# A change to a kernel

A Trainium2 kernel in Tile. Each change is traced through the code before it is run; then its result is given, and at the end why.

## The inputs

From the reference program:

~~~python
kernel_name = 'mk_adj_ffn_d2_adj_256_032f1b'
~~~

The reference program's inputs, by name, type and shape:

~~~text
x: float32 [128, 64, 256]
adj: int32 [128, 64, 64]
L0_gnn_W: float32 [256, 256]
L0_gnn_a: float32 [512, 1]
L0_ffn_router_w: float32 [8, 256]
L0_ffn_w1: float32 [8, 256, 256]
L0_ffn_b1: float32 [8, 256]
L0_ffn_w2: float32 [8, 256, 256]
L0_ffn_b2: float32 [8, 256]
L1_gnn_W: float32 [256, 256]
L1_gnn_a: float32 [512, 1]
L1_ffn_Wg: float32 [256, 8]
L1_ffn_bg: float32 [8]
L1_ffn_bias: float32 [8]
L1_ffn_W1: float32 [8, 256, 512]
L1_ffn_b1: float32 [8, 512]
L1_ffn_W2: float32 [8, 512, 256]
L1_ffn_b2: float32 [8, 256]
~~~

## The kernel

This version passes the check below.

~~~python
from contextlib import ExitStack
import concourse.bass as bass
import concourse.tile as tile
from concourse import mybir
from concourse.masks import make_identity, make_upper_triangular
from concourse._compat import with_exitstack
F32 = mybir.dt.float32
I32 = mybir.dt.int32
AF = mybir.ActivationFunctionType
ALU = mybir.AluOpType
AX = mybir.AxisListType
SP = mybir.EngineType.SP
ORDERED = {SP, mybir.EngineType.PE, mybir.EngineType.DVE, mybir.EngineType.Activation}
P = 128
NG = 64
D = 256
KD = D // P
E = 8
TT = 4
TB = TT * P
NEG_BIG = 9000000000000000.0
LN_EPS = 1e-5
ALPHA = 0.2
SL = 256
ST = SL // P
ROW = [D + 2, D + 4]
META = D
@with_exitstack
def adj_ffn_kernel(
    ctx: ExitStack,
    tc: tile.TileContext,
    x: bass.AP,
    adj: bass.AP,
    gnn_w: list,
    gnn_a: list,
    router: list,
    w1: list,
    b1: list,
    w2: list,
    b2: list,
    bg: bass.AP,
    gbias: bass.AP,
    out: bass.AP,
):
    nc = tc.nc
    N = x.shape[0]
    NT = N // P
    NB = N // TB
    CUT = NB // 2 + 2
    CAP = N + 2 * SL
    SB = 2 * TB // SL
    LAG = 2
    SF = SB * LAG + E - 1
    KS = (2 * LAG + 2) * SB // 2
    HC = [w.shape[2] // P for w in w1]
    O2 = [KD * h * P for h in HC]
    OB2 = [o + h * D for o, h in zip(O2, HC)]
    OB1 = [o + D for o in OB2]
    WC = [o + h for o, h in zip(OB1, HC)]
    const = ctx.enter_context(tc.tile_pool(name="const", bufs=1))
    work = ctx.enter_context(tc.tile_pool(name="work", bufs=3))
    small = ctx.enter_context(tc.tile_pool(name="small", bufs=2))
    slot = ctx.enter_context(tc.tile_pool(name="slot", bufs=2))
    ps_c = ctx.enter_context(tc.tile_pool(name="ps_c", bufs=2, space=bass.MemoryType.PSUM))
    ps_s = ctx.enter_context(tc.tile_pool(name="ps_s", bufs=1, space=bass.MemoryType.PSUM))
    x_t = x.rearrange("(b t p) d -> b p t d", t=TT, p=P)
    adj_t = adj.rearrange("(b t p) j -> b p t j", t=TT, p=P)
    out_t = out.rearrange("(b t p) d -> b p t d", t=TT, p=P)
    def dram(name, shape):
        return nc.dram_tensor(name, shape, F32, kind="Internal").ap()
    lists = [dram(f"lists{l}", (E * CAP + E * SL, ROW[l])) for l in range(2)]
    bcat = [dram(f"bcat{l}", (E, P, D + HC[l])) for l in range(2)]
    mid = dram("mid", (N, D))
    res = [dram(f"res{i}", (2 * N, D)) for i in range(2)]
    mid_t = mid.rearrange("(b t p) d -> b p t d", t=TT, p=P)
    res_t = [r.rearrange("(b t p k) d -> b p t (k d)", t=TT, p=P, k=2) for r in res]
    sums_t = [mid_t, out_t]
    def part(b):
        return int(b >= CUT)
    ident = const.tile([P, P], F32, name="ident")
    make_identity(nc, ident)
    imod = const.tile([P, NG], F32, name="imod")
    nc.gpsimd.tensor_tensor(imod, ident[:, 0:NG], ident[:, NG : 2 * NG], ALU.add)
    same = const.tile([P, P], F32, name="same")
    nc.gpsimd.memset(same, 0.0)
    for g in range(2):
        r = slice(g * NG, (g + 1) * NG)
        nc.gpsimd.memset(same[r, r], 1.0)
    before = const.tile([P, P], F32, name="before")
    make_upper_triangular(nc, before, 1.0, diag=False)
    ones = const.tile([P, P], F32, name="ones")
    nc.gpsimd.memset(ones, 1.0)
    nhalf = const.tile([P, TT], F32, name="nhalf")
    nc.gpsimd.memset(nhalf, -0.5)
    order = const.tile([P, E], F32, name="order")
    eidx = const.tile([P, E + 1], F32, name="eidx")
    start = const.tile([P, E], F32, name="start")
    upto = const.tile([P, E, E], F32, name="upto")
    nc.gpsimd.memset(upto, 0.0)
    for e in range(E):
        nc.gpsimd.memset(order[:, e : e + 1], float(E - e))
        nc.gpsimd.memset(eidx[:, e : e + 1], float(e))
        nc.gpsimd.memset(start[:, e : e + 1], float(e * CAP))
        nc.gpsimd.memset(upto[:, e, 0 : e + 1], 1.0)
    nc.gpsimd.memset(eidx[:, E : E + 1], float(E))
    def counted(name, shape, pattern, base, mult):
        ti = work.tile(shape, I32, tag="adj", name=f"{name}_i")
        nc.gpsimd.iota(ti, pattern=pattern, base=base, channel_multiplier=mult)
        t = const.tile(shape, F32, name=name)
        nc.vector.tensor_copy(t, ti)
        return t
    token2 = counted("token2", [P, NT], [[2 * P, NT]], 0, 2)
    token = counted("token", [P, NT], [[P, NT]], 0, 1)
    place = counted("place", [P, ST], [[P, ST]], 0, 1)
    places = counted("places", [P, SL], [[1, SL]], 0, 0)
    steps = counted("steps", [P, KS], [[SL, KS]], 0, 0)
    snum = counted("snum", [P, SF], [[1, SF]], 0, 0)
    pad = const.tile([P, ST, ROW[1]], F32, name="pad")
    nc.gpsimd.memset(pad, 0.0)
    nc.gpsimd.memset(pad[:, :, META : META + 1], float(2 * N))
    nc.gpsimd.memset(pad[:, :, META + 1 : META + 2], -1.0)
    pT_bd = [const.tile([P, TT, P], F32, name=f"pT_bd{i}") for i in range(3)]
    for t in pT_bd:
        nc.gpsimd.memset(t, 0.0)
    gw = []
    for l in range(2):
        gw.append(const.tile([P, KD, D + 2], F32, name=f"gw{l}"))
        av = const.tile([P, KD, 2], F32, name=f"av{l}")
        nc.sync.dma_start(
            out=gw[l][:, :, 0:D], in_=gnn_w[l].rearrange("(k p) f -> p k f", p=P)
        )
        nc.sync.dma_start(out=av, in_=gnn_a[l])
        wt = work.tile([P, KD, D], F32, tag="xt", name=f"wt{l}", bufs=2)
        for o in range(KD):
            pt = ps_c.tile([P, D], F32, tag="a", name=f"pwt{l}_{o}")
            for k in range(KD):
                nc.tensor.transpose(
                    pt[:, k * P : (k + 1) * P], gw[l][:, k, o * P : (o + 1) * P], ident
                )
            nc.vector.tensor_copy(wt[:, o, :], pt)
        for k in range(KD):
            pa = ps_c.tile([P, 2], F32, tag="a", name=f"pa{l}_{k}")
            for o in range(KD):
                nc.tensor.matmul(
                    pa,
                    lhsT=wt[:, o, k * P : (k + 1) * P],
                    rhs=av[:, o, :],
                    start=(o == 0),
                    stop=(o == KD - 1),
                )
            nc.vector.tensor_copy(gw[l][:, k, D : D + 2], pa)
    rw = []
    for l in range(2):
        t = const.tile([P, KD, E], F32, name=f"rw{l}")
        nc.sync.dma_start(out=t, in_=router[l].rearrange("(k p) e -> p k e", p=P))
        rw.append(t)
    gb2 = const.tile([P, 2, E], F32, name="gb2")
    nc.sync.dma_start(out=gb2[:, 0, :], in_=bg.partition_broadcast(P))
    nc.sync.dma_start(out=gb2[:, 1, :], in_=gbias.partition_broadcast(P))
    def gather_biases(l):
        tb = work.tile([P, E, D + HC[l]], F32, tag="yb", name=f"tb{l}", bufs=2)
        nc.sync.dma_start(
            out=tb[:, :, 0:D],
            in_=b2[l].rearrange("e d -> (e d)").partition_broadcast(P).rearrange(
                "p (e d) -> p e d", e=E
            ),
        )
        nc.sync.dma_start(out=tb[:, :, D : D + HC[l]], in_=b1[l])
        if l == 0:
            nc.vector.tensor_scalar(tb[:, :, 0:D], tb[:, :, 0:D], -2.0, None, ALU.add)
        return tb
    def put_biases(l, tb):
        nc.sync.dma_start(out=bcat[l].rearrange("e p d -> p e d"), in_=tb)
    def ln_stats(xb, name):
        st = small.tile([P, TT, 6], F32, tag="st", name=f"st_{name}")
        mv = small.tile([P, TT, 2], F32, tag="mv", name=f"mv_{name}", bufs=4)
        for t in range(TT):
            nc.vector.bn_stats(st[:, t, :], xb[:, t, :])
            nc.vector.bn_aggr(mv[:, t, :], st[:, t, :])
        ve = small.tile([P, TT], F32, tag="ve", name=f"ve_{name}")
        nc.vector.tensor_scalar(ve, mv[:, :, 1], LN_EPS, None, ALU.add)
        rs = small.tile([P, TT], F32, tag="rs", name=f"rs_{name}", bufs=4)
        nc.gpsimd.tensor_tensor(rs, ve, nhalf, ALU.pow)
        return mv, rs
    def ln_apply(xb, stats, outs, name):
        mv, rs = stats
        nb = small.tile([P, TT], F32, tag="nb", name=f"nb_{name}", bufs=4)
        nc.vector.scalar_tensor_tensor(nb, mv[:, :, 0], -1.0, rs, ALU.mult, ALU.mult)
        for t in range(TT):
            nc.scalar.activation(
                outs(t), xb[:, t, :], AF.Identity, bias=nb[:, t : t + 1], scale=rs[:, t : t + 1]
            )
        return nb
    def transposed(src, tag, ptag, name):
        xt = work.tile([P, KD, TB], F32, tag=tag, name=f"xt_{name}", bufs=2)
        for k in range(KD):
            pt = ps_c.tile([P, TB], F32, tag=ptag, name=f"pt_{name}_{k}")
            for t in range(TT):
                nc.tensor.transpose(
                    pt[:, t * P : (t + 1) * P], src[:, t, k * P : (k + 1) * P], ident
                )
            if k % 2 == 0:
                nc.vector.tensor_copy(xt[:, k, :], pt)
            else:
                nc.scalar.copy(xt[:, k, :], pt)
        return xt
    def attend(l, b, blk):
        name = f"g{l}_{b}"
        xs, yb, ai = blk["in"]
        if l > 0:
            for t in range(TT):
                for k in range(2):
                    nc.vector.scalar_tensor_tensor(
                        xs[:, t, :],
                        yb[:, t, k * D : (k + 1) * D],
                        cs[:, b * TT + t, k : k + 1],
                        xs[:, t, :],
                        ALU.mult,
                        ALU.add,
                    )
        yield
        stats = ln_stats(xs, name)
        m = work.tile([P, TT, NG], F32, tag="cap", name=f"cap_{name}")
        nc.gpsimd.tensor_scalar(m, ai, 0.0, -NEG_BIG, ALU.is_le, ALU.mult)
        yield
        xn = work.tile([P, TT, D], F32, tag="xn", name=f"xn_{name}", bufs=2)
        ln_apply(xs, stats, lambda t: xn[:, t, :], name)
        yield
        xt = transposed(xn, "xt", "a", name)
        yield
        wh = work.tile([P, TT, D + 2], F32, tag="wh", name=f"wh_{name}")
        for t in range(TT):
            pw = ps_c.tile([P, D + 2], F32, tag="a", name=f"pw_{name}_{t}")
            for k in range(KD):
                nc.tensor.matmul(
                    pw,
                    lhsT=xt[:, k, t * P : (t + 1) * P],
                    rhs=gw[l][:, k, :],
                    start=(k == 0),
                    stop=(k == KD - 1),
                )
            nc.scalar.copy(wh[:, t, :], pw)
        yield
        sm2 = work.tile([P, TT, NG], F32, tag="sm2", name=f"sm2_{name}")
        nc.vector.tensor_tensor(
            sm2,
            imod.unsqueeze(1).to_broadcast([P, TT, NG]),
            wh[:, :, D + 1 : D + 2].to_broadcast([P, TT, NG]),
            ALU.mult,
        )
        yield
        pe = ps_c.tile([P, TT, NG], F32, tag="a", name=f"pe_{name}")
        nc.tensor.matmul(pe, lhsT=same, rhs=sm2, start=True, stop=False)
        nc.tensor.matmul(
            pe,
            lhsT=ident,
            rhs=wh[:, :, D : D + 1].to_broadcast([P, TT, NG]),
            start=False,
            stop=True,
        )
        ee = work.tile([P, TT, NG], F32, tag="ee", name=f"ee_{name}")
        if l == 1:
            nc.scalar.copy(ee, pe)
            nc.vector.scalar_tensor_tensor(ee, ee, ALPHA, ee, ALU.mult, ALU.max)
            nc.vector.tensor_tensor(ee, ee, m, ALU.add)
        else:
            nc.vector.tensor_tensor(ee, pe, m, ALU.add)
        mx = small.tile([P, TT], F32, tag="emx", name=f"emx_{name}")
        nc.vector.tensor_reduce(mx, ee, AX.X, ALU.max, negate=True)
        sm = small.tile([P, TT], F32, tag="esm", name=f"esm_{name}")
        for t in range(TT):
            nc.scalar.activation(
                ee[:, t, :], ee[:, t, :], AF.Exp, bias=mx[:, t : t + 1],
                accum_out=sm[:, t : t + 1],
            )
        yield
        rc = small.tile([P, TT], F32, tag="erc", name=f"erc_{name}")
        nc.vector.reciprocal(rc, sm)
        nc.vector.tensor_tensor(ee, ee, rc.unsqueeze(2).to_broadcast([P, TT, NG]), ALU.mult)
        yield
        pp = ps_c.tile([NG, TT, P], F32, tag="a", name=f"pp_{name}")
        for t in range(TT):
            nc.tensor.transpose(pp[:, t, :], ee[:, t, :], ident)
        pT = pT_bd[(NB * l + b + l) % 3]
        nc.vector.tensor_copy(pT[0:NG, :, 0:NG], pp[:, :, 0:NG])
        nc.scalar.copy(pT[NG:P, :, NG:P], pp[:, :, NG:P])
        yield
        po, ex = [], []
        for h in range(TT // 2):
            po.append(ps_c.tile([P, 2, D], F32, tag="a", name=f"po_{name}_{h}"))
            for j in range(2):
                nc.tensor.matmul(
                    po[h][:, j, :],
                    lhsT=pT[:, 2 * h + j, :],
                    rhs=wh[:, 2 * h + j, 0:D],
                    start=True,
                    stop=True,
                )
            ex.append(work.tile([P, 2, D], F32, tag="ex", name=f"ex_{name}_{h}"))
            nc.scalar.activation(ex[h], po[h], AF.Exp)
        yield
        xb = work.tile([P, TT, D], F32, tag="xb", name=f"xb_{name}")
        blk["xb"] = xb
        rs = [slice(2 * h, 2 * h + 2) for h in range(TT // 2)]
        for h, r in enumerate(rs):
            nc.vector.scalar_tensor_tensor(xb[:, r, :], po[h], 0.0, xs[:, r, :], ALU.max, ALU.add)
        yield
        for h, r in enumerate(rs):
            nc.vector.scalar_tensor_tensor(
                xb[:, r, :], ex[h], 1.0, xb[:, r, :], ALU.min, ALU.add
            )
    def largest(lg, name):
        mx = small.tile([P, TT], F32, tag="mx", name=f"mx_{name}", bufs=4)
        nc.vector.tensor_reduce(mx, lg, AX.X, ALU.max)
        eq = small.tile([P, TT, E], F32, tag="eq", name=f"eq_{name}")
        nc.vector.tensor_tensor(
            eq, lg, mx.unsqueeze(2).to_broadcast([P, TT, E]), ALU.is_equal
        )
        nc.vector.tensor_tensor(
            eq, eq, order.unsqueeze(1).to_broadcast([P, TT, E]), ALU.mult
        )
        mo = small.tile([P, TT], F32, tag="mo", name=f"mo_{name}", bufs=4)
        nc.vector.tensor_reduce(mo, eq, AX.X, ALU.max)
        oh = small.tile([P, TT, E], F32, tag="oh", name=f"oh_{name}", bufs=4)
        nc.vector.tensor_tensor(
            oh, eq, mo.unsqueeze(2).to_broadcast([P, TT, E]), ALU.is_equal
        )
        return mx, mo, oh
    cs = const.tile([P, NT, 2], F32, name="cs")
    base = [start, start]
    done = [None, None]
    written = [[], []]
    filled = [[], []]
    summed = []
    def unordered(group, ins, keep=()):
        tc.declare_no_dep(
            ins.ins, group=group, keep=[i.ins for i in keep], reason="different rows"
        )
        tc.add_to_no_dep_group(group, ins.ins)
    def route(l, b, blk):
        name = f"r{l}_{b}"
        xb = blk["xb"]
        stats = ln_stats(xb, name)
        yield
        tn = work.tile([P, TT, ROW[1]], F32, tag="tn", name=f"tn_{name}")
        nb = ln_apply(xb, stats, lambda t: tn[:, t, 0:D], name)
        if l == 0:
            rs1 = small.tile([P, TT], F32, tag="rs1", name=f"rs1_{name}")
            nc.vector.tensor_scalar(rs1, stats[1], 1.0, None, ALU.add)
        yield
        tT = transposed(tn, "tT", "r", name)
        yield
        pl = ps_c.tile([P, TT, E], F32, tag="r", name=f"pl_{name}")
        for t in range(TT):
            for k in range(KD):
                nc.tensor.matmul(
                    pl[:, t, :],
                    lhsT=tT[:, k, t * P : (t + 1) * P],
                    rhs=rw[l][:, k, :],
                    start=(k == 0),
                    stop=(k == KD - 1),
                )
        lg = small.tile([P, TT, E], F32, tag="lg", name=f"lg_{name}")
        if l == 0:
            nc.vector.tensor_copy(lg, pl)
        else:
            nc.vector.tensor_tensor(lg, pl, gb2[:, 0:1, :].to_broadcast([P, TT, E]), ALU.add)
            nc.vector.tensor_tensor(lg, lg, gb2[:, 1:2, :].to_broadcast([P, TT, E]), ALU.add)
        m1, o1, oh1 = largest(lg, f"{name}a")
        if l == 0:
            for t in range(TT):
                nc.scalar.activation(
                    xb[:, t, :], xb[:, t, :], AF.Identity, bias=nb[:, t : t + 1],
                    scale=rs1[:, t : t + 1],
                )
        ins = nc.gpsimd.dma_start(out=sums_t[l][b], in_=xb)
        if l == 1:
            unordered("sums", ins)
            summed.append(ins)
        yield
        l2 = small.tile([P, TT, E], F32, tag="l2", name=f"l2_{name}")
        nc.vector.scalar_tensor_tensor(l2, oh1, -1e30, lg, ALU.mult, ALU.add)
        m2, o2, oh2 = largest(l2, f"{name}b")
        mm = small.tile([P, TT, E], F32, tag="mm", name=f"mm_{name}")
        nc.vector.tensor_tensor(mm, oh1, oh2, ALU.add)
        q = small.tile([P, TT], F32, tag="q", name=f"q_{name}")
        nc.vector.tensor_tensor(q, m2, m1, ALU.subtract)
        yield
        nc.scalar.activation(q, q, AF.Exp)
        yield
        r = slice(b * TT, (b + 1) * TT)
        c1 = small.tile([P, TT], F32, tag="c1", name=f"c1_{name}")
        nc.vector.tensor_scalar(c1, q, 1.0, None, ALU.add)
        nc.vector.tensor_scalar(
            tn[:, :, META + 1 : META + 2], o1.unsqueeze(2), -1.0, float(E), ALU.mult, ALU.add
        )
        if l == 0:
            nc.vector.tensor_copy(tn[:, :, META : META + 1], token2[:, r].unsqueeze(2))
            w1st, w2nd, less = cs[:, r, 0:1], cs[:, r, 1:2], 0.0
        else:
            nc.vector.tensor_copy(tn[:, :, META : META + 1], token[:, r].unsqueeze(2))
            w1st, w2nd, less = tn[:, :, META + 2 : META + 3], tn[:, :, META + 3 : META + 4], 1.0
        nc.vector.reciprocal(w1st, c1.unsqueeze(2))
        nc.vector.scalar_tensor_tensor(
            w2nd, q.unsqueeze(2), less, w1st, ALU.subtract, ALU.mult
        )
        yield
        pn = ps_c.tile([P, 2, TT * E], F32, tag="r", name=f"pn_{name}")
        mf = mm.rearrange("p t e -> p (t e)")
        nc.tensor.matmul(pn[:, 0, :], lhsT=before, rhs=mf, start=True, stop=True)
        nc.tensor.matmul(pn[:, 1, :], lhsT=ones, rhs=mf, start=True, stop=True)
        at = small.tile([P, TT + 1, E], F32, tag="at", name=f"at_{name}", bufs=3)
        nc.vector.tensor_copy(at[:, 0, :], base[l])
        for t in range(TT):
            nc.vector.tensor_tensor(
                at[:, t + 1, :], at[:, t, :], pn[:, 1, t * E : (t + 1) * E], ALU.add
            )
        base[l] = at[:, TT, :]
        ps = small.tile([P, TT, E], F32, tag="ps", name=f"ps_{name}")
        nc.vector.tensor_tensor(
            ps, pn[:, 0, :].rearrange("p (t e) -> p t e", e=E), at[:, 0:TT, :], ALU.add
        )
        pos = small.tile([P, 2, TT], F32, tag="pos", name=f"pos_{name}")
        for k, oh in enumerate((oh1, oh2)):
            nc.vector.tensor_tensor(oh, oh, ps, ALU.mult)
            nc.vector.tensor_reduce(pos[:, k, :], oh, AX.X, ALU.add)
        ix = small.tile([P, 2, TT], I32, tag="ix", name=f"ix_{name}")
        nc.vector.tensor_copy(ix, pos)
        yield
        wr = []
        for t in range(TT):
            for k in range(2):
                ins = nc.gpsimd.indirect_dma_start(
                    out=lists[l],
                    out_offset=bass.IndirectOffsetOnAxis(ap=ix[:, k, t : t + 1], axis=0),
                    in_=tn[:, t, 0 : ROW[l]],
                    in_offset=None,
                )
                unordered(f"lists{l}", ins, keep=filled[l])
                wr.append(ins)
        written[l].append(wr)
        yield
        if b - (CUT if b >= CUT and l == 0 else 0) >= LAG:
            slots.take(l, b, SB, plan(l, f"p{l}_{b}", SB, False))
        if b == NB - 1 or (l == 0 and b == CUT - 1):
            fill_up(l, b)
            slots.take(l, b, SF, plan(l, f"p{l}_{b}r", SF, True), True)
    def fill_up(l, b):
        bi = small.tile([P, E], I32, tag="bi", name=f"bi{l}_{b}")
        nc.vector.tensor_copy(bi, base[l])
        wr = []
        for e in range(E):
            r = nc.values_load(
                bi[0:1, e : e + 1], engines=[SP], min_val=0, max_val=E * CAP - SL,
                skip_runtime_bounds_check_because="a list ends within its room",
            )
            ins = nc.sync.dma_start(
                out=lists[l][bass.ds(r, SL), :].rearrange("(t p) d -> p t d", p=P),
                in_=pad[:, :, 0 : ROW[l]],
            )
            unordered(f"lists{l}", ins)
            wr.append(ins)
        written[l].append(wr)
        filled[l].extend(wr)
    def plan(l, name, n, last):
        if done[l] is None:
            du = small.tile([P, E + 1], F32, tag="du", name=f"du_{name}", bufs=3)
            nc.vector.tensor_scalar(du, eidx, float(CAP // SL), None, ALU.mult)
            done[l] = du
        lf = small.tile([P, E], F32, tag="lf", name=f"lf_{name}")
        nc.vector.scalar_tensor_tensor(lf, done[l][:, 0:E], -float(SL), base[l], ALU.mult, ALU.add)
        gt = small.tile([P, E, KS], F32, tag="gt", name=f"gt_{name}")
        if not last:
            nc.vector.tensor_scalar(lf, lf, float(SL - 1), None, ALU.subtract)
        nc.vector.tensor_tensor(
            gt,
            lf.unsqueeze(2).to_broadcast([P, E, KS]),
            steps.unsqueeze(1).to_broadcast([P, E, KS]),
            ALU.is_gt,
        )
        ns = small.tile([P, E], F32, tag="ns", name=f"ns_{name}")
        nc.vector.tensor_reduce(ns, gt, AX.X, ALU.add)
        cu = small.tile([P, E, E], F32, tag="cu", name=f"cu_{name}")
        nc.vector.tensor_tensor(cu, upto, ns.unsqueeze(1).to_broadcast([P, E, E]), ALU.mult)
        cum = small.tile([P, E], F32, tag="cum", name=f"cum_{name}")
        nc.vector.tensor_reduce(cum, cu, AX.X, ALU.add)
        ge = small.tile([P, SF, E + 1], F32, tag="ge", name=f"ge_{name}")
        nc.vector.tensor_tensor(
            ge[:, 0:n, 0:E],
            cum.unsqueeze(1).to_broadcast([P, n, E]),
            snum[:, 0:n].unsqueeze(2).to_broadcast([P, n, E]),
            ALU.is_le,
        )
        es = small.tile([P, SF], F32, tag="es", name=f"es_{name}", bufs=5)
        nc.vector.tensor_reduce(es[:, 0:n], ge[:, 0:n, 0:E], AX.X, ALU.add)
        pv = small.tile([P, E + 1], F32, tag="pv", name=f"pv_{name}")
        nc.vector.tensor_tensor(pv[:, 0:E], cum, ns, ALU.subtract)
        nc.vector.tensor_scalar(pv[:, E : E + 1], eidx[:, 0:1], float(SB * LAG), None, ALU.add)
        w = small.tile([P, E + 1], F32, tag="w", name=f"w_{name}")
        nc.vector.tensor_tensor(w, done[l], pv, ALU.subtract)
        nc.vector.tensor_tensor(
            ge[:, 0:n, :],
            eidx.unsqueeze(1).to_broadcast([P, n, E + 1]),
            es[:, 0:n].unsqueeze(2).to_broadcast([P, n, E + 1]),
            ALU.is_equal,
        )
        nc.vector.tensor_tensor(
            ge[:, 0:n, :], ge[:, 0:n, :], w.unsqueeze(1).to_broadcast([P, n, E + 1]), ALU.mult
        )
        us = small.tile([P, SF], F32, tag="us", name=f"us_{name}")
        nc.vector.tensor_reduce(us[:, 0:n], ge[:, 0:n, :], AX.X, ALU.add)
        tab = small.tile([P, 2, SF], I32, tag="tab", name=f"tab_{name}", bufs=5)
        nc.vector.tensor_tensor(tab[:, 0, 0:n], us[:, 0:n], snum[:, 0:n], ALU.add)
        nc.vector.tensor_scalar(tab[:, 1, 0:n], es[:, 0:n], float(E - 1), None, ALU.min)
        if last:
            tk = ns
        else:
            tk = small.tile([P, E], F32, tag="tk", name=f"tk_{name}")
            nc.vector.tensor_scalar(tk, pv[:, 0:E], -1.0, float(n), ALU.mult, ALU.add)
            nc.vector.scalar_tensor_tensor(tk, tk, 0.0, ns, ALU.max, ALU.min)
        du = small.tile([P, E + 1], F32, tag="du", name=f"du2_{name}", bufs=3)
        nc.vector.tensor_copy(du[:, E : E + 1], done[l][:, E : E + 1])
        nc.vector.tensor_tensor(du[:, 0:E], done[l][:, 0:E], tk, ALU.add)
        done[l] = du
        if last:
            at = small.tile([P, E], F32, tag="bu", name=f"bu_{name}")
            nc.vector.tensor_scalar(at, du[:, 0:E], float(SL), None, ALU.mult)
            base[l] = at
        return es, tab, sum(written[l], [])
    def fetch(l, name, s, tab, filled):
        u = nc.values_load(
            tab[0:1, 0, s : s + 1], engines=[SP], min_val=0, max_val=(E * CAP + E * SL) // SL - 1,
            skip_runtime_bounds_check_because="the plan's units are within the lists",
        )
        xg = slot.tile([P, ST, ROW[1]], F32, tag="xg", name=f"xg_{name}", bufs=8)
        ins = nc.sync.dma_start(
            out=xg[:, :, 0 : ROW[l]],
            in_=lists[l][bass.ds(u * SL, SL), :].rearrange("(t p) d -> p t d", p=P),
        )
        unordered(f"lists{l}", ins, keep=filled)
        return xg
    class Slots:
        def __init__(self):
            self.all = []
            self.nf = self.nw = self.nx = self.nh = self.ny = 0
            self.limit = 0
            self.ready = None
            self.last = []
        def take(self, l, b, n, plan, rest=False):
            es, tab, ins = plan
            for s in range(n):
                self.all.append(
                    {"l": l, "s": s, "es": es, "tab": tab, "filled": ins,
                     "part": part(b), "sums": list(summed), "rest": rest}
                )
        def fetch(self):
            self.limit = self.nf
            while self.nf < min(len(self.all), self.ny + 8):
                sl = self.all[self.nf]
                sl["xg"] = fetch(sl["l"], f"s{self.nf}", sl["s"], sl["tab"], sl["filled"])
                self.nf += 1
        def weights(self):
            k = self.nw
            self.nw += 1
            sl = self.all[k]
            l = sl["l"]
            e = nc.values_load(
                sl["tab"][0:1, 1, sl["s"] : sl["s"] + 1], engines=[SP], min_val=0, max_val=E - 1,
                skip_runtime_bounds_check_because="the plan's experts are below E",
            )
            wc = slot.tile([P, WC[l]], F32, tag="wc", name=f"wc_s{k}", bufs=4)
            nc.sync.dma_start(
                out=wc[:, 0 : O2[l]].rearrange("p (k f) -> p k f", k=KD),
                in_=w1[l][bass.ds(e, 1), :, :].rearrange("o (k p) f -> p (o k) f", p=P),
            )
            nc.sync.dma_start(
                out=wc[:, O2[l] : OB2[l]].rearrange("p (k f) -> p k f", k=HC[l]),
                in_=w2[l][bass.ds(e, 1), :, :].rearrange("o (k p) f -> p (o k) f", p=P),
            )
            nc.sync.dma_start(
                out=wc[:, OB2[l] : WC[l]],
                in_=bcat[l][bass.ds(e, 1), :, :].rearrange("o p f -> (o p) f"),
            )
            sl["wc"] = wc
        def ahead(self):
            while self.nw < min(self.ny + 4, len(self.all)):
                self.weights()
        def x(self):
            k = self.nx
            if k == min(self.limit, self.nf) or k > self.nh:
                return
            self.nx += 1
            sl = self.all[k]
            self.ahead()
            xg = sl["xg"]
            px = ps_s.tile([P, KD, SL], F32, tag="px", name=f"px_s{k}")
            for c in range(KD):
                for t in range(ST):
                    nc.tensor.transpose(
                        px[:, c, t * P : (t + 1) * P], xg[:, t, c * P : (c + 1) * P], ident
                    )
            xT = slot.tile([P, KD, SL], F32, tag="xT", name=f"xT_s{k}")
            nc.vector.tensor_copy(xT, px)
            to = slot.tile([P, ST], I32, tag="to", name=f"to_s{k}", bufs=8)
            other = xg[:, :, META + 1], sl["es"][:, sl["s"] : sl["s"] + 1]
            if sl["l"] == 0:
                nc.vector.scalar_tensor_tensor(
                    to, *other, xg[:, :, META], ALU.not_equal, ALU.add
                )
            else:
                if sl["rest"]:
                    free = slot.tile([P, ST], F32, tag="free", name=f"free_s{k}")
                    nc.vector.tensor_tensor(free, xg[:, :, META], place, ALU.subtract)
                    le = slot.tile([P, ST, SL], F32, tag="le", name=f"le_s{k}", bufs=1)
                    for t in range(ST):
                        nc.vector.tensor_scalar(
                            le[:, t, :], places, free[:, t : t + 1], None, ALU.is_ge
                        )
                    sl["le"] = le
                else:
                    nc.vector.tensor_copy(to, xg[:, :, META])
                cf = slot.tile([P, ST], F32, tag="cf", name=f"cf_s{k}", bufs=6)
                nc.vector.scalar_tensor_tensor(
                    cf, *other, xg[:, :, META + 3], ALU.not_equal, ALU.mult
                )
                nc.vector.tensor_tensor(cf, cf, xg[:, :, META + 2], ALU.add)
                sl["cf"] = cf
            sl["xT"], sl["to"] = xT, to
        def spare(self, k):
            sl = self.all[k]
            at = sl["xg"][:, :, META]
            le = sl["le"]
            pu = ps_c.tile([P, ST], F32, tag="r", name=f"pu_s{k}")
            for u in range(ST):
                for t in range(ST):
                    nc.tensor.matmul(
                        pu[:, u : u + 1],
                        lhsT=le[:, t, u * P : (u + 1) * P],
                        rhs=ones[:, 0:1],
                        start=(t == 0),
                        stop=(t == ST - 1),
                    )
            ix = slot.tile([P, ST], F32, tag="ix", name=f"ix_s{k}")
            nc.vector.scalar_tensor_tensor(ix, place, -2.0 * N, pu, ALU.add, ALU.add)
            nc.vector.scalar_tensor_tensor(ix, at, 2.0 * N, ix, ALU.is_equal, ALU.mult)
            nc.vector.tensor_tensor(sl["to"], ix, at, ALU.add)
        def h(self):
            k = self.nh
            self.weighted()
            if k == self.nx or k == self.ny + 2:
                return
            self.nh += 1
            sl = self.all[k]
            l = sl["l"]
            wc, xT = sl["wc"], sl["xT"]
            hT = slot.tile([P, HC[l], SL], F32, tag="hT", name=f"hT_s{k}")
            for f in range(0, HC[l], 2):
                ph = ps_s.tile([P, 2, SL], F32, tag="ph", name=f"ph_s{k}_{f}", bufs=2)
                for j in range(2):
                    for c in range(KD):
                        o = c * HC[l] * P + (f + j) * P
                        nc.tensor.matmul(
                            ph[:, j, :],
                            lhsT=wc[:, o : o + P],
                            rhs=xT[:, c, :],
                            start=(c == 0),
                            stop=(c == KD - 1),
                        )
                for j in range(2):
                    nc.scalar.activation(
                        hT[:, f + j, :], ph[:, j, :], AF.Gelu if l == 0 else AF.Relu,
                        bias=wc[:, OB1[l] + f + j : OB1[l] + f + j + 1],
                    )
            sl["hT"] = hT
            if l == 1 and sl["rest"]:
                self.spare(k)
        def y(self):
            k = self.ny
            self.weighted()
            if k == self.nh:
                return
            self.ny += 1
            sl = self.all[k]
            l = sl["l"]
            wc, hT = sl["wc"], sl["hT"]
            py = ps_s.tile([P, ST, D], F32, tag="py", name=f"py_s{k}")
            for t in range(ST):
                for f in range(HC[l]):
                    nc.tensor.matmul(
                        py[:, t, :],
                        lhsT=hT[:, f, t * P : (t + 1) * P],
                        rhs=wc[:, O2[l] + f * D : O2[l] + (f + 1) * D],
                        start=(f == 0),
                        stop=(f == HC[l] - 1),
                    )
            ys = slot.tile([P, ST, D], F32, tag="ys", name=f"ys_s{k}", bufs=4)
            nc.vector.tensor_tensor(
                ys, py, wc[:, OB2[l] : OB1[l]].unsqueeze(1).to_broadcast([P, ST, D]), ALU.add
            )
            sl["ys"] = ys
            for t in range(ST):
                if l == 0:
                    ins = nc.gpsimd.indirect_dma_start(
                        out=res[sl["part"]],
                        out_offset=self.row(sl, t),
                        in_=ys[:, t, :],
                        in_offset=None,
                        bounds_check=2 * N - 1,
                        oob_is_err=False,
                    )
                    unordered(f"res{sl['part']}", ins)
            if l == 1:
                self.ready = k
            self.ahead()
        def row(self, sl, t):
            return bass.IndirectOffsetOnAxis(ap=sl["to"][:, t : t + 1], axis=0)
        def weighted(self):
            k = self.ready
            if k is None:
                return
            self.ready = None
            sl = self.all[k]
            ys, cf = sl["ys"], sl["cf"]
            now = []
            for t in range(ST):
                nc.scalar.activation(
                    ys[:, t, :], ys[:, t, :], AF.Identity, scale=cf[:, t : t + 1]
                )
                ins = nc.gpsimd.indirect_dma_start(
                    out=out,
                    out_offset=self.row(sl, t),
                    in_=ys[:, t, :],
                    in_offset=None,
                    compute_op=ALU.add,
                )
                unordered("sums", ins, keep=self.last + sl["sums"])
                now.append(ins)
            self.last = now
    def load_block(l, b):
        xs = work.tile([P, TT, D], F32, tag="xs", name=f"xs{l}_{b}")
        yb = None
        nc.sync.dma_start(out=xs, in_=(mid_t if l else x_t)[b])
        if l:
            yb = work.tile([P, TT, 2 * D], F32, tag="yb", name=f"yb{l}_{b}", bufs=2)
            nc.sync.dma_start(out=yb, in_=res_t[part(b)][b])
        ai = work.tile([P, TT, NG], I32, tag="adj", name=f"adj{l}_{b}")
        nc.sync.dma_start(out=ai, in_=adj_t[b])
        return xs, yb, ai
    def rest_of_lists(l):
        for e in range(E):
            r = E * CAP + e * SL
            nc.sync.dma_start(
                out=lists[l][r : r + SL, :].rearrange("(t p) d -> p t d", p=P),
                in_=pad[:, :, 0 : ROW[l]],
            )
    tb0 = gather_biases(0)
    ctx.enter_context(tc.manual_schedule(engines=ORDERED))
    slots = Slots()
    blks = [{"l": 0, "b": b} for b in range(NB)] + [{}] + [{"l": 1, "b": b} for b in range(NB)]
    def there(i):
        return 0 <= i < len(blks) and blks[i]
    def load(i):
        if there(i):
            k = blks[i]
            if k["l"]:
                assert all(s["l"] or s["part"] != part(k["b"]) for s in slots.all[slots.ny :])
            k["in"] = load_block(k["l"], k["b"])
            k["a"] = attend(k["l"], k["b"], k)
    def a(i, n=1):
        if there(i):
            for _ in range(n):
                next(blks[i]["a"], None)
    def r(i, n=1):
        if there(i):
            k = blks[i]
            if "r" not in k:
                k["r"] = route(k["l"], k["b"], k)
            for _ in range(n):
                next(k["r"], None)
    h, y, x = slots.h, slots.y, slots.x
    load(0)
    load(1)
    put_biases(0, tb0)
    load(2)
    a(0, 3)
    a(1, 2)
    for t in range(-1, len(blks)):
        n = t + 1
        more = slots.nf - slots.ny > SB or len(slots.all) - slots.ny > SB
        if t >= 0 and t + 3 != NB + 1:
            load(t + 3)
        if t == 1:
            put_biases(1, gather_biases(1))
            rest_of_lists(0)
        if t == 2:
            rest_of_lists(1)
        a(n)
        h()
        x()
        a(n)
        r(t - 1)
        a(n)
        h()
        r(t)
        slots.fetch()
        if more:
            x()
        a(n)
        r(t)
        if t >= 0:
            a(t + 2)
        y()
        a(n)
        (h if more else x)()
        r(t)
        a(n)
        y()
        if t >= 0:
            a(t + 2)
        if more:
            x()
        a(n)
        r(t)
        h()
        a(n)
        if more:
            y()
        x()
        a(n)
        h()
        r(n)
        y()
        a(t + 2)
        r(t)
        r(t)
        y()
        slots.fetch()
        x()
        r(n)
        r(t)
        if t + 3 == NB + 1:
            load(t + 3)
    r(len(blks) - 1)
    slots.fetch()
    h()
    x()
    while slots.ny < len(slots.all):
        h()
        x()
        y()
        slots.fetch()
    slots.weighted()
def kernel(**inputs):
    import numpy as _np
    import concourse.bacc as _bacc
    from concourse.bass_utils import run_bass_kernel_spmd as _run
    a = {n: _np.ascontiguousarray(v) for n, v in inputs.items()}
    def laid(v):
        return _np.ascontiguousarray(v)
    def scores(v):
        return laid(v.reshape(2, KD, P).transpose(2, 1, 0))
    def hidden(v):
        return laid(v.reshape(E, -1, P).transpose(2, 0, 1))
    nc = _bacc.Bacc("TRN2", target_bir_lowering=False, num_devices=1)
    arrays = {}
    def given(name, v):
        arrays[f"in_{name}_dram"] = v
        return nc.dram_tensor(
            f"in_{name}_dram", v.shape, mybir.dt.from_np(v.dtype), kind="ExternalInput"
        ).ap()
    n, g, d = a["x"].shape
    args = [
        given("x", a["x"].reshape(n * g, d)),
        given("adj", a["adj"].reshape(n * g, g)),
        [given(f"gnn_w{l}", a[f"L{l}_gnn_W"]) for l in range(2)],
        [given(f"gnn_a{l}", scores(a[f"L{l}_gnn_a"])) for l in range(2)],
        [given("router0", laid(a["L0_ffn_router_w"].T)), given("router1", a["L1_ffn_Wg"])],
        [given("w1_0", a["L0_ffn_w1"]), given("w1_1", a["L1_ffn_W1"])],
        [given("b1_0", hidden(a["L0_ffn_b1"])), given("b1_1", hidden(a["L1_ffn_b1"]))],
        [given("w2_0", a["L0_ffn_w2"]), given("w2_1", a["L1_ffn_W2"])],
        [given("b2_0", a["L0_ffn_b2"]), given("b2_1", a["L1_ffn_b2"])],
        given("bg", a["L1_ffn_bg"]),
        given("bias", a["L1_ffn_bias"]),
    ]
    out = nc.dram_tensor("out_dram", (n * g, d), F32, kind="ExternalOutput").ap()
    with tile.TileContext(nc) as tc:
        adj_ffn_kernel(tc, *args, out)
    r = _run(nc, [arrays], core_ids=[0])
    return r.results[0]["out_dram"].reshape(n, g, d)
~~~

## The check

Each version is built for the chip and then run in the instruction-level simulator with its race detector on. The run must end, and the outputs must be finite and agree with the reference within bounds. A version can fail by a data race, a semaphore race, a deadlock, NaN or inf, wrong values, a read of memory that it has not written, or a refusal by the build. The simulator fills memory that was never written with NaN and refuses most reads of bytes that still belong to an earlier tile. Tile gives a tile its slot at its first write; tiles of one tag take their slots in the order in which the code first writes them, while other ready work may be reordered; a deadlock over slots is found when the kernel is built.

## Change 1, to the kernel above

~~~diff
--- before.py
+++ after.py
@@ -49,6 +49,7 @@
     CUT = NB // 2 + 2
     CAP = N + 2 * SL
     SB = 2 * TB // SL
+    FIRST = 3
     LAG = 2
     SF = SB * LAG + E - 1
     KS = (2 * LAG + 2) * SB // 2
@@ -77,6 +78,7 @@
     sums_t = [mid_t, out_t]
     def part(b):
         return int(b >= CUT)
+    ctx.enter_context(tc.manual_schedule(engines=ORDERED))
     ident = const.tile([P, P], F32, name="ident")
     make_identity(nc, ident)
     imod = const.tile([P, NG], F32, name="imod")
@@ -86,12 +88,12 @@
     for g in range(2):
         r = slice(g * NG, (g + 1) * NG)
         nc.gpsimd.memset(same[r, r], 1.0)
+    nhalf = const.tile([P, TT], F32, name="nhalf")
+    nc.gpsimd.memset(nhalf, -0.5)
     before = const.tile([P, P], F32, name="before")
     make_upper_triangular(nc, before, 1.0, diag=False)
     ones = const.tile([P, P], F32, name="ones")
     nc.gpsimd.memset(ones, 1.0)
-    nhalf = const.tile([P, TT], F32, name="nhalf")
-    nc.gpsimd.memset(nhalf, -0.5)
     order = const.tile([P, E], F32, name="order")
     eidx = const.tile([P, E + 1], F32, name="eidx")
     start = const.tile([P, E], F32, name="start")
@@ -103,18 +105,6 @@
         nc.gpsimd.memset(start[:, e : e + 1], float(e * CAP))
         nc.gpsimd.memset(upto[:, e, 0 : e + 1], 1.0)
     nc.gpsimd.memset(eidx[:, E : E + 1], float(E))
-    def counted(name, shape, pattern, base, mult):
-        ti = work.tile(shape, I32, tag="adj", name=f"{name}_i")
-        nc.gpsimd.iota(ti, pattern=pattern, base=base, channel_multiplier=mult)
-        t = const.tile(shape, F32, name=name)
-        nc.vector.tensor_copy(t, ti)
-        return t
-    token2 = counted("token2", [P, NT], [[2 * P, NT]], 0, 2)
-    token = counted("token", [P, NT], [[P, NT]], 0, 1)
-    place = counted("place", [P, ST], [[P, ST]], 0, 1)
-    places = counted("places", [P, SL], [[1, SL]], 0, 0)
-    steps = counted("steps", [P, KS], [[SL, KS]], 0, 0)
-    snum = counted("snum", [P, SF], [[1, SF]], 0, 0)
     pad = const.tile([P, ST, ROW[1]], F32, name="pad")
     nc.gpsimd.memset(pad, 0.0)
     nc.gpsimd.memset(pad[:, :, META : META + 1], float(2 * N))
@@ -122,14 +112,15 @@
     pT_bd = [const.tile([P, TT, P], F32, name=f"pT_bd{i}") for i in range(3)]
     for t in pT_bd:
         nc.gpsimd.memset(t, 0.0)
-    gw = []
-    for l in range(2):
+    gw, av = [], []
+    def load_gw(l):
         gw.append(const.tile([P, KD, D + 2], F32, name=f"gw{l}"))
-        av = const.tile([P, KD, 2], F32, name=f"av{l}")
+        av.append(const.tile([P, KD, 2], F32, name=f"av{l}"))
         nc.sync.dma_start(
             out=gw[l][:, :, 0:D], in_=gnn_w[l].rearrange("(k p) f -> p k f", p=P)
         )
-        nc.sync.dma_start(out=av, in_=gnn_a[l])
+        nc.sync.dma_start(out=av[l], in_=gnn_a[l])
+    def make_gw(l):
         wt = work.tile([P, KD, D], F32, tag="xt", name=f"wt{l}", bufs=2)
         for o in range(KD):
             pt = ps_c.tile([P, D], F32, tag="a", name=f"pwt{l}_{o}")
@@ -137,26 +128,31 @@
                 nc.tensor.transpose(
                     pt[:, k * P : (k + 1) * P], gw[l][:, k, o * P : (o + 1) * P], ident
                 )
-            nc.vector.tensor_copy(wt[:, o, :], pt)
+            nc.scalar.copy(wt[:, o, :], pt)
         for k in range(KD):
             pa = ps_c.tile([P, 2], F32, tag="a", name=f"pa{l}_{k}")
             for o in range(KD):
                 nc.tensor.matmul(
                     pa,
                     lhsT=wt[:, o, k * P : (k + 1) * P],
-                    rhs=av[:, o, :],
+                    rhs=av[l][:, o, :],
                     start=(o == 0),
                     stop=(o == KD - 1),
                 )
-            nc.vector.tensor_copy(gw[l][:, k, D : D + 2], pa)
-    rw = []
-    for l in range(2):
-        t = const.tile([P, KD, E], F32, name=f"rw{l}")
-        nc.sync.dma_start(out=t, in_=router[l].rearrange("(k p) e -> p k e", p=P))
-        rw.append(t)
+            nc.scalar.copy(gw[l][:, k, D : D + 2], pa)
+    rw = [const.tile([P, KD, E], F32, name=f"rw{l}") for l in range(2)]
     gb2 = const.tile([P, 2, E], F32, name="gb2")
-    nc.sync.dma_start(out=gb2[:, 0, :], in_=bg.partition_broadcast(P))
-    nc.sync.dma_start(out=gb2[:, 1, :], in_=gbias.partition_broadcast(P))
+    def load_router():
+        for l in range(2):
+            nc.sync.dma_start(out=rw[l], in_=router[l].rearrange("(k p) e -> p k e", p=P))
+        nc.sync.dma_start(out=gb2[:, 0, :], in_=bg.partition_broadcast(P))
+        nc.sync.dma_start(out=gb2[:, 1, :], in_=gbias.partition_broadcast(P))
+    def counted(name, shape, pattern, base, mult):
+        ti = work.tile(shape, I32, tag="cap", name=f"{name}_i")
+        nc.gpsimd.iota(ti, pattern=pattern, base=base, channel_multiplier=mult)
+        t = const.tile(shape, F32, name=name)
+        nc.vector.tensor_copy(t, ti)
+        return t
     def gather_biases(l):
         tb = work.tile([P, E, D + HC[l]], F32, tag="yb", name=f"tb{l}", bufs=2)
         nc.sync.dma_start(
@@ -191,7 +187,7 @@
                 outs(t), xb[:, t, :], AF.Identity, bias=nb[:, t : t + 1], scale=rs[:, t : t + 1]
             )
         return nb
-    def transposed(src, tag, ptag, name):
+    def transposed(src, tag, ptag, name, both):
         xt = work.tile([P, KD, TB], F32, tag=tag, name=f"xt_{name}", bufs=2)
         for k in range(KD):
             pt = ps_c.tile([P, TB], F32, tag=ptag, name=f"pt_{name}_{k}")
@@ -199,7 +195,7 @@
                 nc.tensor.transpose(
                     pt[:, t * P : (t + 1) * P], src[:, t, k * P : (k + 1) * P], ident
                 )
-            if k % 2 == 0:
+            if k % 2 == 0 and not both:
                 nc.vector.tensor_copy(xt[:, k, :], pt)
             else:
                 nc.scalar.copy(xt[:, k, :], pt)
@@ -226,7 +222,7 @@
         xn = work.tile([P, TT, D], F32, tag="xn", name=f"xn_{name}", bufs=2)
         ln_apply(xs, stats, lambda t: xn[:, t, :], name)
         yield
-        xt = transposed(xn, "xt", "a", name)
+        xt = transposed(xn, "xt", "a", name, l == 0 and b < FIRST)
         yield
         wh = work.tile([P, TT, D + 2], F32, tag="wh", name=f"wh_{name}")
         for t in range(TT):
@@ -348,7 +344,7 @@
             rs1 = small.tile([P, TT], F32, tag="rs1", name=f"rs1_{name}")
             nc.vector.tensor_scalar(rs1, stats[1], 1.0, None, ALU.add)
         yield
-        tT = transposed(tn, "tT", "r", name)
+        tT = transposed(tn, "tT", "r", name, l == 0 and b < FIRST)
         yield
         pl = ps_c.tile([P, TT, E], F32, tag="r", name=f"pl_{name}")
         for t in range(TT):
@@ -736,10 +732,12 @@
                 unordered("sums", ins, keep=self.last + sl["sums"])
                 now.append(ins)
             self.last = now
-    def load_block(l, b):
+    def load_block(l, b, first=None):
         xs = work.tile([P, TT, D], F32, tag="xs", name=f"xs{l}_{b}")
         yb = None
         nc.sync.dma_start(out=xs, in_=(mid_t if l else x_t)[b])
+        if first:
+            first()
         if l:
             yb = work.tile([P, TT, 2 * D], F32, tag="yb", name=f"yb{l}_{b}", bufs=2)
             nc.sync.dma_start(out=yb, in_=res_t[part(b)][b])
@@ -753,18 +751,16 @@
                 out=lists[l][r : r + SL, :].rearrange("(t p) d -> p t d", p=P),
                 in_=pad[:, :, 0 : ROW[l]],
             )
-    tb0 = gather_biases(0)
-    ctx.enter_context(tc.manual_schedule(engines=ORDERED))
     slots = Slots()
     blks = [{"l": 0, "b": b} for b in range(NB)] + [{}] + [{"l": 1, "b": b} for b in range(NB)]
     def there(i):
         return 0 <= i < len(blks) and blks[i]
-    def load(i):
+    def load(i, first=None):
         if there(i):
             k = blks[i]
             if k["l"]:
                 assert all(s["l"] or s["part"] != part(k["b"]) for s in slots.all[slots.ny :])
-            k["in"] = load_block(k["l"], k["b"])
+            k["in"] = load_block(k["l"], k["b"], first)
             k["a"] = attend(k["l"], k["b"], k)
     def a(i, n=1):
         if there(i):
@@ -778,21 +774,51 @@
             for _ in range(n):
                 next(k["r"], None)
     h, y, x = slots.h, slots.y, slots.x
-    load(0)
+    load(0, lambda: load_gw(0))
     load(1)
-    put_biases(0, tb0)
     load(2)
-    a(0, 3)
+    load_router()
+    a(0, 2)
+    make_gw(0)
+    a(0)
     a(1, 2)
-    for t in range(-1, len(blks)):
+    token2 = counted("token2", [P, NT], [[2 * P, NT]], 0, 2)
+    token = counted("token", [P, NT], [[P, NT]], 0, 1)
+    place = counted("place", [P, ST], [[P, ST]], 0, 1)
+    chains = [(2 * b, [(a, b)] * (9 if b == 0 else 10) + [(r, b)] * 10) for b in range(FIRST)]
+    chains[1] = (1, chains[1][1])
+    chains[2] = (2, [(a, 2)] * 2 + chains[2][1])
+    chains.append((11, [(a, FIRST)] * 12 + [(r, FIRST)] * 2))
+    chains.append((20, [(a, FIRST + 1)] * 3))
+    turn = 0
+    while any(c for _, c in chains):
+        for first, chain in chains:
+            if turn >= first and chain:
+                stage, b = chain.pop(0)
+                stage(b)
+        if turn == 2:
+            places = counted("places", [P, SL], [[1, SL]], 0, 0)
+            steps = counted("steps", [P, KS], [[SL, KS]], 0, 0)
+            snum = counted("snum", [P, SF], [[1, SF]], 0, 0)
+            tb0 = gather_biases(0)
+        if turn == 5:
+            put_biases(0, tb0)
+            load_gw(1)
+        if turn in (8, 10, 12):
+            load(FIRST + (turn - 8) // 2)
+        if turn == 11:
+            make_gw(1)
+        turn += 1
+    slots.fetch()
+    for t in range(FIRST, len(blks)):
         n = t + 1
         more = slots.nf - slots.ny > SB or len(slots.all) - slots.ny > SB
-        if t >= 0 and t + 3 != NB + 1:
+        if t + 3 != NB + 1:
             load(t + 3)
-        if t == 1:
+        if t == FIRST:
             put_biases(1, gather_biases(1))
             rest_of_lists(0)
-        if t == 2:
+        if t == FIRST + 1:
             rest_of_lists(1)
         a(n)
         h()
@@ -807,16 +833,14 @@
             x()
         a(n)
         r(t)
-        if t >= 0:
-            a(t + 2)
+        a(t + 2)
         y()
         a(n)
         (h if more else x)()
         r(t)
         a(n)
         y()
-        if t >= 0:
-            a(t + 2)
+        a(t + 2)
         if more:
             x()
         a(n)
~~~

### Trace

1. The hunks in order.
- `FIRST = 3`: a new Python constant.
- `ctx.enter_context(tc.manual_schedule(engines=ORDERED))` moves ahead of the constants, so the setup on SP, PE, DVE and Activation is now in program order too.
- `nhalf` is written earlier on GpSimd.
- `counted` moves down and its tag changes from `adj` to `cap` (bufs=3).
- `load_gw`/`make_gw` split the weight setup. `av` becomes a list. The copies out of PSUM tag `a` go to `nc.scalar.copy`.
- `load_router` delays the `rw` and `gb2` loads.
- `transposed(..., both)` puts all copies on ScalarE for l=0, b<3.
- `load_block(..., first)` runs a callback after the `xs` load.
- The prologue is a `chains` scheduler over turns, followed by `slots.fetch()`.
- The main loop starts at t=3. `put_biases(1)` and `rest_of_lists` move to t=3 and t=4.

2. Segment counts. `attend` has 11 yields, so 12 segments: 1 residual, 2 stats and `m`, 3 `xn`, 4 `xt`, 5 `wh`, 6 `sm2`, 7 `pe`/`ee`, 8 `rc`, 9 `pp`, 10 `po`/`ex`, 11 `xb` from `po`, 12 `xb` from `ex`. `route` has 10 segments.
Before the turns, block 0 has 3 segments (`a(0, 2)`, then `a(0)`) and block 1 has 2. The chains give 9, 10 and 12 more, which makes 12 each. Ten `r` steps finish the three routes. Block 3 gets 12 `a` and 2 `r`; block 4 gets 3 `a`. That matches the steady state at the start of t=3: each iteration makes 9 `a(n)`, 3 `a(t + 2)` and 2 `r(n)` calls. `r(t - 1)` at t=3 is a harmless no-op on a spent generator. The counts close.

3. Names and first writes. Is `token2` bound before `route` segment 7 of block 0? Yes: it is made before the chains, and that segment runs at turn 15. `snum` and `steps` are made at turn 2, while the first `plan` runs at turn 23. `gw[0]` is loaded in `load(0, lambda: load_gw(0))` and completed by `make_gw(0)` before segment 5. `gw[1]` is loaded at turn 5 and completed at turn 11. `load(3)`, at turn 8, precedes block 3's first segment at turn 11. `nc.scalar.copy` from PSUM to SBUF is legal, since the Trainium skill's PSUM page lets ScalarE read PSUM. Closed.

4. Tag `cap`, 3 slots. `m_g0_0` and `m_g0_1` stay live until their segment 7. `token2_i`, `token_i`, `place_i` and later `places_i`, `steps_i`, `snum_i` come meanwhile. Could `token_i` wait for `m_g0_0`, whose DVE reader comes later? Slots come from a free pool, and `token2_i` is freed by its own `nc.vector.tensor_copy(t, ti)`, earlier in DVE order, so the third slot cycles. No block.

5. The early `slots.fetch()`. It reads `lists[0]` before `rest_of_lists(0)` is issued. The non-final plan takes 4 units. After three blocks there are 3072 entries, and at most 8·255 = 2040 lie in partial units, so at least 5 whole units exist and none of the four reads touches the rest area. `keep=filled` holds the scatters of blocks 0 to 2. `rest_of_lists` is outside the group, so its ordinary dependencies remain. Closed.

6. The chains by turn. With the start turns 0, 1, 2 and 11:
- block 0 runs segment τ+4 (segment 10 at turn 6, 11 at turn 7, route 1 at turn 9);
- block 1 runs segment τ+2 (segment 7 at turn 5, 10 at turn 8, 11 at turn 9);
- block 2 runs segment τ−1 (segment 5 at turn 6, 7 at turn 8, 10 at turn 11, 11 at turn 12).
Several blocks now share PSUM tag `a`, whose pool is `tc.tile_pool(name="ps_c", bufs=2, ...)`. Segment 10 takes both slots: `po.append(ps_c.tile([P, 2, D], F32, tag="a", ...))` for h=0 and h=1. They stay taken until segment 11's `scalar_tensor_tensor(xb[:, r, :], po[h], 0.0, ...)` on DVE, one turn later. Can something between the two segments need an `a` tile and hold DVE up?

7. Turn 6. Block 0 takes both slots. Block 1's segment 8 uses no PSUM; its DVE reciprocal needs `sm`, written by ScalarE at turn 5. Block 2's segment 5 wants `pw`, so PE waits, and `nc.scalar.copy(wh[:, t, :], pw)` waits on ScalarE. The next DVE work is block 0's segment 11, first in turn 7, whose `po` matmuls come before `pw` on PE. It runs and frees the slots. This turn closes.

8. Turn 8, in chain order:
- Block 0, segment 12: DVE on `ex`, no PSUM.
- Block 1, segment 10: `po_g0_1_0` and `po_g0_1_1` take both `a` slots.
- Block 2, segment 7: `pe = ps_c.tile([P, TT, NG], F32, tag="a", ...)`, two matmuls into it, then, since l=0, `nc.vector.tensor_tensor(ee, pe, m, ALU.add)`.
At turn 9 block 0's route 1 comes first on DVE, then block 1's segment 11, the last reader of both `po` tiles.
`pe` is first written after the two `po` tiles, so it needs one of them released. The release needs block 1's segment 11 on DVE. DVE is in `ORDERED`, so that instruction stands behind block 2's `tensor_tensor(ee, pe, m, ...)` of turn 8. That add needs the matmul into `pe`. The cycle is: `pe` slot → DVE read of `po` → DVE add of `pe` → `pe` matmul.

9. Test for a way out. Could DVE take segment 11 first? No: `DVE` is in the ordered set and the manual schedule is entered before this code. Could `pe` use another slot? Tag `a` has 2, and `r` is a separate tag. Could ScalarE's `Exp` of `po` free it? No: the DVE read in segment 11 is also an accessor, and it is written after `pe`. The old loop gave block t+2 only segments 1 to 3 while block n ran segments 4 to 12, so no `pe` could fall between `po` and its reader; this interleaving is new. It does not depend on timing.

10. A second place of the same kind. Block 2's segment 10 at turn 11 takes both slots, then `make_gw(1)` at the end of that turn needs `pwt1_0` on PE. At turn 12 block 0's route segment 4 issues the `pl` matmuls behind it on the ordered PE queue, and its DVE `tensor_copy(lg, pl)` precedes block 2's segment 11 in the same turn. PE waits on DVE and DVE waits on PE again. The ScalarE copies in `make_gw` do not avoid this.

11. Other places, briefly. Block 3's `po` at turn 20 is released at turn 21; between them block 4's segments 1 and 2 and the routes of blocks 0 to 2 use no `a` tile. `tb0`'s DVE op follows its own DMA. The DMA order of `put_biases(0)` at turn 5 precedes any weights read of `bcat[0]`. Nothing else closes a cycle.

12. Weighing. The turn-8 cycle is certain on every schedule, because both DVE instructions are in program order and the tag has exactly two slots. The turn-11/12 cycle comes later. No data fault can be met before it, since slot deadlocks are found when the kernel is built. Forecast: the build reports a deadlock over the PSUM slots of tag `a`, with `pe_g0_2` waiting for block 1's `po`.

Verdict before the run: it deadlocks (chance of passing: 4 in 100).

### Result

The version deadlocked.

~~~text
DeadlockException: Deadlock detected!
Tile xs0_4_505 (needed by I-506, InstDMACopy from kernel.py::738) is waiting for a slot of tag 'xs' of pool 'work' (bufs=3); all of that tag's slots are held by xs0_1_155, xs0_2_159, xs0_3_463.
Tile pe_g0_2_451 (needed by I-452, InstMatmult from kernel.py::249) is waiting for a slot of tag 'a' of pool 'ps_c' (bufs=2); all of that tag's slots are held by po_g0_1_0_441, po_g0_1_1_446.
If the tiles on a line above must be live at the same time, raise bufs= for their tag or give some of them another tag.
  line 910, in kernel: with tile.TileContext(nc) as tc:
~~~

## Trying a fix

Steps 8 and 10 hold. `pe_g0_2` waits at `bufs=2` for `po_g0_1_0` and `po_g0_1_1`; `xs0_4` waits behind `xs0_1`, whose last reader is the same blocked segment 11. The repair must put that DVE read in the turn that writes `po`, also for block 2 before `make_gw(1)`.

~~~diff
--- before.py
+++ after.py
@@ -295,5 +295,6 @@
             ex.append(work.tile([P, 2, D], F32, tag="ex", name=f"ex_{name}_{h}"))
             nc.scalar.activation(ex[h], po[h], AF.Exp)
-        yield
+        if l or b >= FIRST:
+            yield
         xb = work.tile([P, TT, D], F32, tag="xb", name=f"xb_{name}")
         blk["xb"] = xb
~~~

For blocks 0 to 2 the DVE reads of `po` now precede any later tile of tag `a`, which covers turn 8 and `make_gw(1)` at turn 11. Each of these blocks has 11 segments, so its last `a` step does nothing and its route keeps its turns. Block 3 keeps its yield, with no `a` tile between turns 20 and 21. The recounted tags `ex`, `xs`, `xb`, `xt` and `r` close. The remaining risk is a race in the early fetch, hidden so far by the build failure. Chance of passing: 80 in 100.

The patched version passed the check.

The run confirms that joining segments 10 and 11 for blocks 0 to 2 of layer 0 lets the build finish and the check pass; the patched version was not run on a chip. It does not show the turn 11 cycle apart from the turn 8 one. The patch cures the fault and keeps the chains. It gives up the turn between writing `po` and its first DVE read in those blocks. Block 3 keeps that gap safely. So the try's "must put that DVE read in the turn that writes `po`" is too strict: the read need only come before a later tile of tag `a` can hold DVE up.

## Why change 1 failed

A slot of a tag is free only once every accessor of its tile has run, and DVE, being in `ORDERED`, may not take that last read ahead of an add that itself needs the slot. The rule comes from the fixed `bufs` of the pool and the program order of `manual_schedule`. Before the change, block t+2 got only segments 1 to 3 while block n ran segments 4 to 12, so no other block asked for tag `a` in between.

On a chip. The build stops while the instructions are being ordered, so no program exists and nothing reaches a chip.

The trace in hindsight. The forecast was right, and step 8 decided it. Step 11 is false in "block 4's segments 1 and 2 and the routes of blocks 0 to 2". Block 3 writes `po` in turn 20 and reads it last in its segment 11 in turn 21, so only block 4's segment 1 and block 2's route segment 8 lie between. Neither uses tag `a`, so its conclusion stands. Step 10's second cycle, with `make_gw(1)` at the end of turn 11, recounts correctly; no run shows it, and the patched version lacks it, since block 2's `po` reads now come before `make_gw(1)` on DVE.

To carry over. When a change interleaves several blocks on engines held to program order, list for each pool tag which tiles stay live between one block's steps. Then look at every other request for that tag, from another block or from setup code such as `make_gw(1)`, that is written before the release and that finds all slots taken. No instruction that waits for it, directly or through the program order of another engine, may stand ahead of the releasing instruction on that instruction's engine.
